# A change to a kernel

A Trainium2 kernel in raw Bass. Each change is traced through the code before it is run; then its result is given, and at the end why.

## The inputs

The reference program's inputs, by name, type and shape:

~~~text
x: float32 [32, 128, 128]
ctx_1024: float32 [32, 128, 128]
mask_BxS2_if1: int32 [32, 128]
L0_attn_W_in: float32 [128, 512]
L0_attn_conv_w: float32 [256, 1, 4]
L0_attn_conv_b: float32 [256]
L0_attn_W_x: float32 [256, 96]
L0_attn_W_dt: float32 [64, 256]
L0_attn_b_dt: float32 [256]
L0_attn_W_out: float32 [256, 128]
L0_attn_A_log: float32 [256, 16]
L0_attn_D: float32 [256]
L0_xattn_Wq: float32 [128, 128]
L0_xattn_Wk: float32 [128, 128]
L0_xattn_Wv: float32 [128, 128]
L0_xattn_Wo: float32 [128, 128]
L0_xattn_bo: float32 [128]
L0_ffn_gate_w: float32 [8, 128]
L0_ffn_w1: float32 [8, 512, 128]
L0_ffn_w2: float32 [8, 128, 512]
L0_ffn_w3: float32 [8, 512, 128]
~~~

## The kernel

This version passes the check below. Parts that the changes do not touch are left out, as marked.

~~~python
import concourse.bass as bass
from concourse import mybir
from contextlib import ExitStack
F32 = mybir.dt.float32
BF16 = mybir.dt.bfloat16
I32 = mybir.dt.int32
U32 = mybir.dt.uint32
ALU = mybir.AluOpType
ACT = mybir.ActivationFunctionType
AX = mybir.AxisListType
P = 128
B, L, D = 32, 128, 128
S = 4
G = B // S
T = S * L
DIN, NST, DTR, KCONV = 256, 16, 64, 4
H, HD = 16, 8
AHEAD = 3
E, F = 8, 512
FC = F // P
STRIDE = B * L + P
NT = (2 * B * L + E * (P - 1)) // P + 1
NT += -NT % 8
ROW = D + 2
EPS = 1e-5
NEG = -1e30
RESET = 1e25
ROUTER_LINKS, GAPS, CHOSEN = 24, 7, 11
def build(nc, a, out):
    ctx = ExitStack()
    with ctx:
        def sb(name, shape, dt=F32):
            return ctx.enter_context(nc.sbuf_tensor(name, shape, dt))
        def sem(name):
            return ctx.enter_context(nc.semaphore(name))
        ident = sb("ident", [P, P])
        identb = sb("identb", [P, P], BF16)
        w_in = sb("w_in", [P, 2 * DIN])
        w_conv = sb("w_conv", [P, KCONV, DIN])
        conv_b = sb("conv_b", [P, 2])
        w_dtl = sb("w_dtl", [P, 2, DTR])
        w_bc = sb("w_bc", [P, 2, 3, 2 * NST])
        w_dt = sb("w_dt", [DTR, DIN])
        b_dt = sb("b_dt", [P, 2])
        w_out = sb("w_out", [P, 2, D])
        a_log = sb("a_log", [P, 2, NST])
        a_neg = sb("a_neg", [P, 2, NST])
        d_col = sb("d_col", [P, 2])
        d_diag = sb("d_diag", [P, 2, P])
        sel32 = sb("sel32", [96, 2 * NST])
# ... lines 51 to 86 left out
        bu = scan[:, 0]
        hst = scan[:, 1]
        hc = sb("hc", [P, 3, 2, T])
        yg = zabs
        sx = sb("sx", [P, S, D])
        stats = sb("stats", [P, S, 6])
        mv = sb("mv", [P, S, 2])
        lnv = sb("lnv", [P, S])
        rstd = sb("rstd", [P, S])
        x1 = sb("x1", [P, S, D])
        x1b = sb("x1b", [P, S, D])
        cn = sb("cn", [P, S, D])
        cT = sb("cT", [P, T])
        rot = sb("rot", [P, 4, T])
        bc_rest = rot[0:96, 0, :]
        conv_taps = rot[:, 0:2, :].rearrange("p a t -> p (a t)").rearrange("p (k c) -> p k c", k=KCONV)
        qk = sb("qk", [P, 2, T])
        k_heads = scan[:, 0, 0:2].rearrange("p a b t -> p (a b) t")
        ao_own = scan[:, 1, 0].rearrange("p b (j q) -> p b j q", j=4)
        v = sb("v", [P, S, D])
        pad = sb("pad", [P, T])
        mbias = sb("mbias", [P, S, L], BF16)
        smax = sb("smax", [P, 2, H])
        nmax = sb("nmax", [P, 2, H])
        den = sb("den", [P, 2, H])
        prob = sb("prob", [P, 2, 4, 4, L])
        w2 = prob[:, :, :, :, :].rearrange("p a j c m -> p (a j) c m")
        pT = sb("pT", [P, 2, 4, L])
        rden = sb("rden", [P, 2, H])
        aoT = sb("aoT", [P, T])
        x1T = aoT
        x2 = sb("x2", [P, S, ROW])
        x2_all = sb("x2_all", [P, B, D])
        x2T = cT
        lg = sb("lg", [P, S, E])
        m8 = sb("m8", [P, S, 8])
        i8 = sb("i8", [P, S, 8], U32)
        idxf = sb("idxf", [P, S, 2])
        oh = sb("oh", [P, S, 2, E])
        ohb = sb("ohb", [P, S, E], BF16)
        lab = sb("lab", [P, S, E])
        fac = sb("fac", [P, S, 2, E])
        gap = sb("gap", [P, S, 2, E])
# ... lines 130 to 163 left out
        place = sb("place", [P, 8])
        dest = sb("dest", [P, 8], I32)
        yk = [x[:, :, :].rearrange("p k (s d) -> p (k s) d", s=S) for x in (du, u, sres, zabs)]
        acc = (sx, pT[:, 0])
        fstats = pT[:, 1, 0, 0:2 * S * 6].rearrange("p (b s k) -> p b s k", b=2, k=6)
        fmv = pT[:, 1, 1, 0:2 * S * 2].rearrange("p (b s k) -> p b s k", b=2, k=2)
        frstd = pT[:, 1, 2, 0:2 * S].rearrange("p (b s) -> p b s", b=2)
        fin = (x1, x1b)
        bank = [ctx.enter_context(nc.psum_tensor(f"bank{i}", [P, 512], F32)) for i in (0, 1)]
        quad = ctx.enter_context(nc.psum_tensor("quad", [P, 4, 512], F32))
        bank += [quad[:, i] for i in range(4)]
        pair = ctx.enter_context(nc.psum_tensor("pair", [P, 2, 512], F32))
        bank += [pair[:, i] for i in range(2)]
        bank = [b if i > 1 else b[:, :] for i, b in enumerate(bank)]
        y_ps = quad[:, 2:4]
        xg = nc.dram_tensor("xg", (E * STRIDE + P, ROW), F32, kind="Internal").ap()
        y2 = nc.dram_tensor("y2", (2 * B * L + (NT + 1) * P, D), F32, kind="Internal").ap()
        y2r = y2[0:2 * B * L, :].rearrange("(g s t k) d -> g t s (k d)", s=S, t=L, k=2)
        names = """passed w_load w_later w13_load pool_const dve_const act_const
        x_load ctx_load mask_load w2_load xT_ps xT_sb conv_ps res_ps u_sb sres_sb bc_ps dtl_ps bc_hi bc_res1 bc_mid_s bc3_sb dtl_sb
        z_ps zabs_sb zexp_sb softp delta_sb du_sb delta_set
        b_ps b_sb bu_sb a_ps h_sb c_ps hc_sb y_sum yg_sb o_ps
        ln_sum ln_stat ln_var ln_log ln_rstd x1_sb x1b_sb ln_part x1T_ps x1T_sb cT_ps cT_sb proj_ps v_ps v_sb rot_sb qk_sb k_heads_sb
        pad_sb mask_sb s_ps s_max s_neg p_sb rden_sb pn_sb pT_ps pT_sb pT3_sb pv_ps ao_own_sb aoT_sb wo_ps
        x2_sb x2T_ps x2T_sb lg_ps route gexp_sb rank_ps pos_sb scat x2_sent
        tail tail_store table_sb table_link
        xs_load0 xs_load1 xs_load2 xs_load3 xsT_ps xsT_sb up_ps silu_sb gate_sb gT_ps gT_sb y_ps_s y_sb place_sb dest_sb y_out0 y_out1 y_out2 y_out3
        yk_load0 yk_load1 yk_load2 yk_load3 acc_s f_sum f_stat f_var f_log f_rstd fin_sb fin_rest fin_store0 fin_store1""".split()
        s = {n: sem(n) for n in names}
        xr = a["x"].rearrange("(g s) t d -> g t s d", s=S)
        cr = a["ctx_1024"].rearrange("(g s) t d -> g t s d", s=S)
        mr = a["mask"].rearrange("(g t) -> g t", t=T)
        outr = out.rearrange("(g s) t d -> g t s d", s=S)
        block = ctx.enter_context(nc.Block())
        W_LOADS, W_LATER = [], []
        def load(dst, src):
            W_LOADS.append((dst, src))
        def load_later(dst, src):
            W_LATER.append((dst, src))
        load(w_in[:, :], a["W_in"])
        load(conv_taps, a["conv_w"].partition_broadcast(P))
        load(conv_b[:, :], a["conv_b"])
        load(w_dtl[:, :, :], a["W_x"][:, :, 0:DTR])
# ... lines 207 to 218 left out
        NW, NL = len(W_LOADS), len(W_LATER)
        def early(eng, which):
            for n in which.split():
                eng.sem_inc(s[n], 16 if n in ("fin_store0", "fin_store1") else 1)
        def plain(eng):
            eng.sem_inc(s["passed"], 1)
        @block.sync
        def _(sp):
# ... lines 227 to 232 left out
            def group_in(g, dst, src, count):
                sp.dma_start(dst[:, :, :], src[bass.ds(g, 1)].rearrange("g t s d -> (g t) s d")).then_inc(s[count], 16)
            def mask_in(g):
                sp.dma_start(mask_b[:, :], mr[bass.ds(g, 1)].rearrange("a t -> (a t)").partition_broadcast(P)).then_inc(s["mask_load"], 16)
# ... lines 237 to 240 left out
            with sp.Fori(0, G - 1) as g:
                sp.wait_ge(s["cT_ps"], g + 1)
                plain(sp)
                group_in(g + 1, cn, cr, "ctx_load")
                sp.wait_ge(s["ln_sum"], 1 + g * 2 + 1)
                plain(sp)
                group_in(g + 1, xn, xr, "x_load")
                sp.wait_ge(s["pad_sb"], 1 + g + 1)
                plain(sp)
                mask_in(g + 1)
            sp.wait_ge(s["pv_ps"], G * 4 * S)
# ... lines 252 to 260 left out
            def rows_in(j, b):
                r = sp.value_load(table[0:1, 1, bass.ds(j, 1)], min_val=0, max_val=E * STRIDE)
                sp.dma_start(xs[:, b, :], xg[bass.ds(r, P), :]).then_inc(s[f"xs_load{b}"], 16)
# ... lines 264 to 269 left out
            with sp.Fori(0, NT // 4) as it:
                for b in range(4):
                    j = it * 4 + b
                    sp.wait_ge(s["xsT_ps"], 1 + j + 4)
                    plain(sp)
                    sp.wait_ge(s["dest_sb"], j + 4)
                    plain(sp)
                    rows_in(j + 7, (b + 3) % 4)
            def results_in(g, b):
                sp.dma_start(yk[b].rearrange("p (s k) d -> p s (k d)", k=2), y2r[bass.ds(g, 1)].rearrange("g t s d -> (g t) s d")).then_inc(s[f"yk_load{b}"], 16)
            def store(g, b):
                for n in ("fin_sb", "fin_rest"):
                    sp.wait_ge(s[n], (g + 1) * (S // 2))
                    if not isinstance(g, int):
                        plain(sp)
                sp.dma_start(outr[bass.ds(g, 1)].rearrange("g t s d -> (g t) s d"), fin[b][:, :, :]).then_inc(s[f"fin_store{b}"], 16)
            for b in range(4):
# ... lines 287 to 298 left out
        def _(pool):
            g_ = nc.gpsimd
            early(pool, "pad_sb delta_sb bu_sb x2_sent")
            cs = [0]
            def link(ins):
                cs[0] += 1
                ins.then_inc(s["pool_const"], 1)
                pool.wait_ge(s["pool_const"], cs[0])
            link(g_.memset(ident[:, :], 0.0))
            link(g_.affine_select(out=ident[:, :], in_=ident[:, :], compare_op=ALU.not_equal, fill=1.0, base=0,
                                  pattern=[[-1, P]], channel_multiplier=1))
            link(g_.memset(causal[:, :], 0.0))
            link(g_.affine_select(out=causal[:, :], in_=causal[:, :], compare_op=ALU.is_ge, fill=NEG, base=0,
                                  pattern=[[-1, L]], channel_multiplier=1))
            link(g_.memset(ones_b[:, :], 1.0))
            link(g_.affine_select(out=tri[:, :], in_=ones_b[:, :], compare_op=ALU.is_gt, fill=0.0, base=0,
                                  pattern=[[1, P]], channel_multiplier=-1))
            link(g_.memset(zrow[:, :], 0.0))
            link(g_.iota(zrow[:, D:D + 1], pattern=[[1, 1]], base=2 * B * L, channel_multiplier=1, allow_small_or_imprecise_dtypes=True))
            link(g_.memset(zrow[:, D + 1:D + 2], -1.0))
            link(g_.memset(xT[:, :, :], 0.0))
            link(g_.memset(eps_col[:, :], EPS))
            link(g_.memset(one_col[:, :], 1.0))
            link(g_.memset(ones8[:, :], 1.0))
            link(g_.iota(iota8[:, :], pattern=[[1, E]], base=0, channel_multiplier=0, allow_small_or_imprecise_dtypes=True))
            link(g_.iota(base[:, :], pattern=[[STRIDE, E]], base=0, channel_multiplier=0, allow_small_or_imprecise_dtypes=True))
            link(g_.iota(erow[:, :], pattern=[[STRIDE, E]], base=0, channel_multiplier=0, allow_small_or_imprecise_dtypes=True))
            link(g_.iota(tok2[:, :], pattern=[[2 * L, S]], base=0, channel_multiplier=2, allow_small_or_imprecise_dtypes=True))
            link(g_.iota(k128[:, :], pattern=[[P, B]], base=0, channel_multiplier=0, allow_small_or_imprecise_dtypes=True))
            link(g_.iota(jrow[:, :], pattern=[[1, NT + 8]], base=0, channel_multiplier=0, allow_small_or_imprecise_dtypes=True))
            def work(g):
                pool.wait_ge(s["softp"], g + 1)
                pool.wait_ge(s["a_ps"], 1 + g * 2 * NST)
                g_.tensor_tensor(delta[:, :, :], zpos[:, :, :], zabs[:, :, :], ALU.add).then_inc(s["delta_sb"], 1)
                pool.wait_ge(s["delta_sb"], 1 + g + 1)
                g_.tensor_tensor(du[:, :, :], delta[:, :, :], u[:, :, :], ALU.mult).then_inc(s["du_sb"], 1)
                pool.wait_ge(s["du_sb"], g + 1)
                plain(pool)
                for h in range(2):
                    last = g_.memset(delta[:, h, :].rearrange("p (s t) -> p s t", s=S)[:, :, 0:1], RESET)
                    last.then_inc(s["delta_set"], 1)
                for n in range(NST):
                    pool.wait_ge(s["b_sb"], 1 + g * NST + n + 1)
                    pool.wait_ge(s["h_sb"], 1 + g * 2 * NST + max(0, 2 * n - 4))
                    g_.tensor_tensor(bu[:, n % 3], du[:, :, :], b_row[:, n % AHEAD, :].unsqueeze(1).broadcast_to((P, 2, T)),
                                     ALU.mult).then_inc(s["bu_sb"], 1)
                pool.wait_ge(s["mask_load"], g * 16 + 16)
                plain(pool)
                g_.tensor_scalar(pad[:, :], mask_b[:, :], 0.0, NEG, ALU.is_equal, ALU.mult).then_inc(s["pad_sb"], 1)
                pool.wait_ge(s["pad_sb"], 1 + g + 1)
                pool.wait_ge(s["s_ps"], 1 + g * 8)
                g_.tensor_tensor(mbias[:, :, :], pad[:, :].rearrange("p (s t) -> p s t", s=S),
                                 causal[:, :].unsqueeze(1).broadcast_to((P, S, L)), ALU.add).then_inc(s["mask_sb"], 1)
                for i in (1, 0):
                    pool.wait_ge(s["rot_sb"], g * 4 + 4 - 2 * i)
                    g_.tensor_tensor(qk[:, i, :], rot[:, 2 * i, :], rot[:, 2 * i + 1, :], ALU.add).then_inc(s["qk_sb"], 1)
                pool.wait_ge(s["x1_sb"], g * S + S)
                pool.wait_ge(s["ln_sum"], 1 + g * 2)
                g_.tensor_tensor(x1b[:, :, :], x1[:, :, :], bo_b[:, :].unsqueeze(1).broadcast_to((P, S, D)), ALU.add).then_inc(s["x1b_sb"], 1)
            def scatter(g):
                pool.wait_ge(s["pos_sb"], 1 + g + 1)
                plain(pool)
                for t in range(S):
                    for k in range(2):
                        pool.indirect_dma_start(xg[:, :], bass.IndirectOffsetOnAxis(ap=pos[:, t, k:k + 1], axis=0),
                                                x2[:, t, :], None).then_inc(s["scat"], 16)
                pool.wait_ge(s["scat"], (g + 1) * 2 * S * 16)
                pool.sem_inc(s["x2_sent"], 1)
# ... lines 367 to 372 left out
            with pool.Fori(0, NT // 8) as it:
                for b in range(8):
                    pool.wait_ge(s["y_sb"], 1 + it * 8 + b + 1)
                    plain(pool)
                    pool.indirect_dma_start(y2[:, :], bass.IndirectOffsetOnAxis(ap=dest[:, b:b + 1], axis=0),
                                            ys[:, b % 4, :], None).then_inc(s[f"y_out{b % 4}"], 16)
            with pool.Fori(0, G // 2) as it:
                for b in range(2):
                    pool.wait_ge(s["f_rstd"], 2 * it + b + 1)
                    plain(pool)
                    pool.wait_ge(s[f"fin_store{b}"], 16 + it * 16)
                    plain(pool)
                    for t in range(S // 2, S):
                        g_.tensor_scalar(fin[b][:, t, :], acc[b][:, t, :], fmv[:, b, t, 0:1], frstd[:, b, t:t + 1],
                                         ALU.subtract, ALU.mult).then_inc(s["fin_rest"], 1)
        @block.scalar
        def _(act):
            A = nc.scalar.activation
            early(act, "a_ps b_sb")
            for dst, src in W_LOADS[1::2]:
                act.dma_start(dst, src).then_inc(s["w_load"], 16)
# ... lines 394 to 397 left out
            def x_in(m):
                act.wait_ge(s["xT_ps"], m + 1)
                A(xT[:, :, KCONV - 1:], bank[7].rearrange("p (s t) -> p s t", s=S), ACT.Copy).then_inc(s["xT_sb"], 1)
            def silus(m):
                nc.scalar.preload_act_table_set("silu_and_others")
                for h in range(2):
                    act.wait_ge(s["conv_ps"], m * 2 + h + 1)
                    A(u[:, h, :], bank[h], ACT.Silu, bias=conv_b[:, h:h + 1]).then_inc(s["u_sb"], 1)
                for h in range(2):
                    act.wait_ge(s["res_ps"], m * 2 + h + 1)
                    A(sres[:, h, :], bank[6 + h], ACT.Silu).then_inc(s["sres_sb"], 1)
                nc.scalar.preload_act_table_set("natural_log_exp_and_others")
            def bc_hi(m):
                act.wait_ge(s["bc_ps"], m + 1)
                A(bc3[:, :], bank[0][0:96, :], ACT.Copy).then_inc(s["bc_hi"], 1)
                act.wait_ge(s["dtl_ps"], m + 1)
                A(dtl[:, :], bank[1][0:DTR, :], ACT.Copy).then_inc(s["dtl_sb"], 1)
            def bc_middle(m):
                act.wait_ge(s["bc_res1"], m + 1)
                A(bc_mid[:, :], bc_rest[:, :], ACT.Copy).then_inc(s["bc_mid_s"], 1)
            def step_parts(m, h):
                act.wait_ge(s["delta_sb"], 1 + m)
                act.wait_ge(s["z_ps"], m * 2 + h + 1)
                A(zabs[:, h, :], bank[1], ACT.Abs, bias=b_dt[:, h:h + 1]).then_inc(s["zabs_sb"], 1)
                A(zpos[:, h, :], bank[1], ACT.Relu, bias=b_dt[:, h:h + 1]).then_inc(s["zabs_sb"], 1)
            def step_exp(m):
                act.wait_ge(s["zabs_sb"], m * 4 + 4)
                A(zabs[:, :, :], zabs[:, :, :], ACT.Exp, scale=-1.0).then_inc(s["zexp_sb"], 1)
            def step_log(m):
                act.wait_ge(s["zexp_sb"], m + 1)
                A(zabs[:, :, :], zabs[:, :, :], ACT.Ln, bias=one_col[:, :]).then_inc(s["softp"], 1)
            def b_out(m, n):
                act.wait_ge(s["b_ps"], m * NST + n + 1)
                act.wait_ge(s["bu_sb"], 1 + m * NST + max(0, n - AHEAD + 1))
                A(b_row[:, n % AHEAD, :], bank[n % 2], ACT.Copy).then_inc(s["b_sb"], 1)
            def decay(m, n):
                for h in range(2):
                    act.wait_ge(s["h_sb"], 1 + m * 2 * NST + max(0, 2 * n + h - 1))
                    A(bank[6 + h], delta[:, h, :], ACT.Exp, scale=a_neg[:, h, n:n + 1]).then_inc(s["a_ps"], 1)
            def scan_start(m):
                for n in range(AHEAD - 1):
                    b_out(m, n)
                act.wait_ge(s["delta_set"], m * 2 + 2)
                decay(m, 0)
            def group(g, last):
                for n in range(1, NST):
                    decay(g, n)
                    if n + AHEAD - 1 < NST:
                        b_out(g, n + AHEAD - 1)
                def ln_scale(k):
                    act.wait_ge(s["ln_var"], g * 2 + k + 1)
                    A(lnv[:, :], mv[:, :, 1], ACT.Ln, bias=eps_col[:, :]).then_inc(s["ln_log"], 1)
                    act.wait_ge(s["ln_log"], g * 2 + k + 1)
                    A(rstd[:, :], lnv[:, :], ACT.Exp, scale=-0.5).then_inc(s["ln_rstd"], 1)
                def exps(t, k):
                    act.wait_ge(s["s_neg"], g * 8 + 2 * t + k + 1)
                    if t >= 2:
                        act.wait_ge(s["pT_ps"], g * 16 + 4 * (t - 2) + 2 * k + 2)
                    for h in range(8 * k, 8 * k + 8):
                        c, j = divmod(h, 4)
                        last = A(prob[:, t % 2, c, j, :], bank[2 + c][:, j * L:(j + 1) * L], ACT.Exp, bias=nmax[:, t % 2, h:h + 1],
                                 accum_out=den[:, t % 2, h:h + 1])
                    last.then_inc(s["p_sb"], 1)
                def pT_out(t, c):
                    act.wait_ge(s["pT_ps"], g * 16 + 4 * t + c + 1)
                    A(pT[:, c % 2], bank[6 + c % 2].rearrange("p (j q) -> p j q", j=4), ACT.Copy).then_inc(s["pT_sb"], 1)
                act.wait_ge(s["cT_ps"], g + 1)
                A(cT[:, :], bank[1], ACT.Copy).then_inc(s["cT_sb"], 1)
                ln_scale(0)
                act.wait_ge(s["x1T_ps"], g + 1)
                A(x1T[:, :], bank[0], ACT.Copy).then_inc(s["x1T_sb"], 1)
                if not last:
                    x_in(g + 1)
                act.wait_ge(s["v_ps"], g + 1)
                A(v[:, :, :], bank[6].rearrange("p (s d) -> p s d", s=S), ACT.Copy).then_inc(s["v_sb"], 1)
                if not last:
                    silus(g + 1)
                exps(0, 0)
                if not last:
                    bc_hi(g + 1)
                exps(0, 1)
                for t in range(S):
                    for k in range(2):
                        pT_out(t, 2 * k)
                        if k == 0:
                            pT_out(t, 1)
                        if t == 0 and not last:
                            step_parts(g + 1, k)
                            if k == 0:
                                bc_middle(g + 1)
                        if t + 1 < S:
                            exps(t + 1, k)
                        if t == 1 and not last:
                            (step_exp, step_log)[k](g + 1)
                ln_scale(1)
                if not last:
                    scan_start(g + 1)
                act.wait_ge(s["x2T_ps"], g + 1)
                A(x2T[:, :], bank[3], ACT.Copy).then_inc(s["x2T_sb"], 1)
                if not last:
                    b_out(g + 1, AHEAD - 1)
                act.wait_ge(s["route"], 1 + g * ROUTER_LINKS + GAPS)
                A(gexp[:, :, :, :], gap[:, :, :, :], ACT.Exp, scale=-1.0).then_inc(s["gexp_sb"], 1)
# ... lines 501 to 513 left out
            def x_out(j, b):
                act.wait_ge(s["xsT_ps"], 1 + j + 1)
                A(xsT[:, b, :], bank[7][:, b * P:(b + 1) * P], ACT.Copy).then_inc(s["xsT_sb"], 1)
            def silu(j, b):
                act.wait_ge(s["up_ps"], 1 + 2 * j + 1)
                A(sl[:, b, :], bank[b], ACT.Silu).then_inc(s["silu_sb"], 1)
# ... lines 520 to 526 left out
            with act.Fori(0, NT // 2) as it:
                for b in range(2):
                    j = it * 2 + b
                    act.wait_ge(s["gT_ps"], j + 1)
                    A(gT[:, b], bank[4 + b].rearrange("p (c n) -> p c n", c=FC), ACT.Copy).then_inc(s["gT_sb"], 1)
                    x_out(j + 3, 1 - b)
                    silu(j + 2, b)
# ... lines 534 to 543 left out
        def _(dve):
            v_ = nc.vector
            TT = v_.tensor_tensor
            early(dve, "ln_sum h_sb hc_sb acc_s route pos_sb gate_sb y_sb")
            dve.wait_ge(s["pool_const"], 19)
            v_.tensor_copy(identb[:, :], ident[:, :]).then_inc(s["dve_const"], 1)
# ... lines 550 to 552 left out
            v_.tensor_reduce(out=own[:, :], in_=hot[:, :].rearrange("p (c j) -> p j c", c=4), axis=AX.X, op=ALU.add).then_inc(s["dve_const"], 1)
            v_.tensor_copy(sel[:, :, :], sel32[:, :].unsqueeze(2).broadcast_to((96, 2 * NST, P))).then_inc(s["dve_const"], 1)
            dve.wait_ge(s["w_load"], 16 * NW)
            TT(w_conv[:, :, :], conv_taps, w_in[:, 0:DIN].unsqueeze(1).broadcast_to((P, KCONV, DIN)), ALU.mult).then_inc(s["dve_const"], 1)
            for h in range(2):
                last = v_.tensor_scalar(d_diag[:, h, :], ident[:, :], d_col[:, h:h + 1], None, ALU.mult)
            last.then_inc(s["dve_const"], 1)
            dve.wait_ge(s["act_const"], 1)
            v_.tensor_scalar(a_neg[:, :, :], a_neg[:, :, :], -1.0, None, ALU.mult).then_inc(s["dve_const"], 1)
            dve.wait_ge(s["dve_const"], 8)
            def layer_norm(src, res, dst, g, k, added=range(S)):
                r = slice(added[0], S)
                TT(sx[:, r, :], src[:, r, :], res[:, r, :], ALU.add).then_inc(s["ln_sum"], 1)
                dve.wait_ge(s["ln_sum"], 1 + g * 2 + k + 1)
                for t in added:
                    end = v_.bn_stats(stats[:, t, :], sx[:, t, :])
                end.then_inc(s["ln_stat"], 1)
                dve.wait_ge(s["ln_stat"], g * 2 + k + 1)
                plain(dve)
                for t in range(S):
                    end = v_.bn_aggr(mv[:, t, :], stats[:, t, :])
                end.then_inc(s["ln_var"], 1)
                dve.wait_ge(s["ln_rstd"], g * 2 + k + 1)
                for t in range(S):
                    v_.tensor_scalar(dst[:, t, 0:D], sx[:, t, :], mv[:, t, 0:1], rstd[:, t:t + 1], ALU.subtract, ALU.mult).then_inc(s[("x1_sb", "x2_sb")[k]], 1)
            def bc_residue(m):
                dve.wait_ge(s["bc_hi"], m + 1)
                TT(bc_rest[:, :], bank[0][0:96, :], bc3[:, :], ALU.subtract).then_inc(s["bc_res1"], 1)
            def bc_low(m):
                dve.wait_ge(s["bc_mid_s"], m + 1)
                TT(bc3[64:96, :], bc_rest[64:96, :], bc_mid[64:96, :], ALU.subtract).then_inc(s["bc3_sb"], 1)
                v_.tensor_copy(bc3[32:64, :], bc_mid[32:64, :]).then_inc(s["bc3_sb"], 1)
            def states(m, n):
                dve.wait_ge(s["hc_sb"], 1 + m * NST + max(0, n - 2))
                for h in range(2):
                    dve.wait_ge(s["a_ps"], 1 + m * 2 * NST + 2 * n + h + 1)
                    dve.wait_ge(s["bu_sb"], 1 + m * NST + n + 1)
                    v_.tensor_tensor_scan(hst[:, n % 3, h, :], bank[6 + h], bu[:, n % 3, h, :], 0.0, ALU.mult, ALU.add).then_inc(s["h_sb"], 1)
            def group(g, last):
                def times_c(n):
                    dve.wait_ge(s["h_sb"], 1 + g * 2 * NST + 2 * n + 2)
                    dve.wait_ge(s["c_ps"], g * NST + n + 1)
                    dve.wait_ge(s["y_sum"], 1 + g * NST + max(0, n - 2))
                    TT(hc[:, n % 3], hst[:, n % 3], bank[2 + n % 2].unsqueeze(1).broadcast_to((P, 2, T)), ALU.mult).then_inc(s["hc_sb"], 1)
                for n in range(2, NST):
                    times_c(n - 2)
                    states(g, n)
                times_c(NST - 2)
                times_c(NST - 1)
                dve.wait_ge(s["y_sum"], 1 + g * NST + NST)
                dve.wait_ge(s["sres_sb"], g * 2 + 2)
                TT(yg[:, :, :], y_ps, sres[:, :, :], ALU.mult).then_inc(s["yg_sb"], 1)
                dve.wait_ge(s["o_ps"], g + 1)
                layer_norm(bank[0].rearrange("p (s d) -> p s d", s=S), xn, x1, g, 0)
                for n, i in enumerate((2, 3, 0, 1)):
                    bk = 2 + i
                    dve.wait_ge(s["proj_ps"], g * 4 + n + 1)
                    TT(rot[:, i, :].rearrange("p (s t) -> p s t", s=S), bank[bk].rearrange("p (s t) -> p s t", s=S),
                       rope[:, i, :].unsqueeze(1).broadcast_to((P, S, L)), ALU.mult).then_inc(s["rot_sb"], 1)
                dve.wait_ge(s["qk_sb"], g * 2 + 2)
                for j in range(4):
                    v_.tensor_scalar(k_heads[:, j, :], qk[:, 1, :], own[:, j:j + 1], None, ALU.mult).then_inc(s["k_heads_sb"], 1)
                def maxima(t, k):
                    sc = quad[:, 2 * k:2 * k + 2].rearrange("p c (j m) -> p (c j) m", j=4)
                    hs = slice(8 * k, 8 * k + 8)
                    dve.wait_ge(s["s_ps"], 1 + g * 8 + 2 * t + k + 1)
                    v_.tensor_reduce(out=smax[:, t % 2, hs], in_=sc, axis=AX.X, op=ALU.max).then_inc(s["s_max"], 1)
                    dve.wait_ge(s["s_max"], g * 8 + 2 * t + k + 1)
                    v_.tensor_scalar(nmax[:, t % 2, hs], smax[:, t % 2, hs], -1.0, None, ALU.mult).then_inc(s["s_neg"], 1)
                def normed(t, k):
                    hs = slice(8 * k, 8 * k + 8)
                    dve.wait_ge(s["p_sb"], g * 8 + 2 * t + k + 1)
                    v_.reciprocal(rden[:, t % 2, hs], den[:, t % 2, hs]).then_inc(s["rden_sb"], 1)
                    dve.wait_ge(s["rden_sb"], g * 8 + 2 * t + k + 1)
                    pr = prob[:, t % 2, 2 * k:2 * k + 2].rearrange("p c j m -> p (c j) m")
                    TT(pr, pr, rden[:, t % 2, hs].unsqueeze(2).broadcast_to((P, 8, L)), ALU.mult).then_inc(s["pn_sb"], 1)
                def pT_out(t):
                    dve.wait_ge(s["pT_ps"], g * 16 + 4 * t + 4)
                    v_.tensor_copy(pT[:, 1], bank[7].rearrange("p (j q) -> p j q", j=4)).then_inc(s["pT3_sb"], 1)
                def own_heads(t):
                    dve.wait_ge(s["pv_ps"], g * 4 * S + 4 * t + 4)
                    TT(ao_own[:, t % 2], bank[t % 2].rearrange("p (j q) -> p j q", j=4), own[:, :].unsqueeze(2).broadcast_to((P, 4, L)),
                       ALU.mult).then_inc(s["ao_own_sb"], 1)
                    dve.wait_ge(s["ao_own_sb"], g * S + t + 1)
                    v_.tensor_reduce(out=aoT[:, t * L:(t + 1) * L], in_=ao_own[:, t % 2].rearrange("p j q -> p q j"), axis=AX.X,
                                     op=ALU.add).then_inc(s["aoT_sb"], 1)
                for k in range(2):
                    maxima(0, k)
                if not last:
                    bc_residue(g + 1)
                for k in range(2):
                    normed(0, k)
                for t in range(S):
                    if t + 1 < S:
# ... lines 647 to 651 left out
                        normed(t + 1, 0)
                        if t == 0 and not last:
                            bc_low(g + 1)
                        normed(t + 1, 1)
# ... lines 656 to 660 left out
                dve.wait_ge(s["ln_part"], g + 1)
                plain(dve)
                for t in range(S - 1):
                    v_.bn_stats(stats[:, t, :], sx[:, t, :])
# ... lines 665 to 669 left out
                def step(ins, wait=True):
                    c[0] += 1
                    ins.then_inc(s["route"], 1)
                    if wait:
                        dve.wait_ge(s["route"], 1 + g * ROUTER_LINKS + c[0])
                def both(x):
                    return x.unsqueeze(2).broadcast_to((P, S, 2, E))
                dve.wait_ge(s["x2_sb"], g * S + S)
                step(v_.tensor_copy(x2_all[:, bass.ds(g * S, S), :], x2[:, :, 0:D]), False)
# ... lines 679 to 731 left out
            def tlink(ins):
                k[0] += 1
                ins.then_inc(s["table_link"], 1)
                dve.wait_ge(s["table_link"], k[0])
# ... lines 736 to 751 left out
            def gate(j, b):
                dve.wait_ge(s["up_ps"], 1 + 2 * j + 2)
                dve.wait_ge(s["silu_sb"], j + 1)
                TT(gg[:, b, :], sl[:, b, :], bank[2 + b], ALU.mult).then_inc(s["gate_sb"], 1)
            def destinations(j, load, turn, slot):
                dve.wait_ge(s[f"xs_load{load}"], turn * 16 + 16)
                second = xs[:, load, D + 1:D + 2]
                v_.tensor_scalar(spare[:, slot:slot + 1], second, 0.0, j128[:, bass.ds(j, 1)], ALU.is_lt, ALU.mult)
                v_.scalar_tensor_tensor(place[:, slot:slot + 1], second, t_e[:, bass.ds(j, 1)], xs[:, load, D:D + 1],
                                        ALU.is_equal, ALU.add).then_inc(s["place_sb"], 1)
                dve.wait_ge(s["place_sb"], j + 1)
                TT(dest[:, slot:slot + 1], spare[:, slot:slot + 1], place[:, slot:slot + 1], ALU.add).then_inc(s["dest_sb"], 1)
            def eight_tiles(it):
                for b in range(8):
                    j = it * 8 + b
                    gate(j + 2, b % 2)
                    dve.wait_ge(s["y_ps_s"], j + 1)
                    if not (isinstance(it, int) and b < 4):
                        dve.wait_ge(s[f"y_out{b % 4}"], (2 * it + b // 4) * 16)
                    v_.tensor_copy(ys[:, b % 4, :], bank[6][:, b % 2 * P:(b % 2 + 1) * P]).then_inc(s["y_sb"], 1)
                    destinations(j + 3, (b + 3) % 4, 2 * it + (b + 3) // 4, (b + 3) % 8)
# ... lines 773 to 779 left out
            def combine(g, load, turn):
                b = load % 2
                dve.wait_ge(s[f"yk_load{load}"], (turn + 1) * 16)
                if not (isinstance(g, int) and g < 2):
                    dve.wait_ge(s["fin_sb"], (g - 1) * (S // 2))
                    dve.wait_ge(s["fin_rest"], (g - 1) * (S // 2))
                for k in range(2):
                    for t in range(S):
                        src = x2_all[:, bass.ds(g * S + t, 1), :].rearrange("p a d -> p (a d)") if k == 0 else acc[b][:, t, :]
                        v_.scalar_tensor_tensor(acc[b][:, t, :], yk[load][:, 2 * t + k, :],
                                                gates_all[:, bass.ds(g * S + t, 1), k], src, ALU.mult, ALU.add).then_inc(s["acc_s"], 1)
                    dve.wait_ge(s["acc_s"], 1 + g * 2 * S + (k + 1) * S)
                for t in range(S):
                    end = v_.bn_stats(fstats[:, b, t, :], acc[b][:, t, :])
                end.then_inc(s["f_stat"], 1)
                dve.wait_ge(s["f_stat"], g + 1)
                plain(dve)
                for t in range(S):
                    end = v_.bn_aggr(fmv[:, b, t, :], fstats[:, b, t, :])
                end.then_inc(s["f_var"], 1)
            def last_norm(g, b, turn):
                dve.wait_ge(s["f_rstd"], g + 1)
                dve.wait_ge(s[f"fin_store{b}"], 16 + turn * 16)
                for t in range(S // 2):
                    v_.tensor_scalar(fin[b][:, t, :], acc[b][:, t, :], fmv[:, b, t, 0:1], frstd[:, b, t:t + 1],
                                     ALU.subtract, ALU.mult).then_inc(s["fin_sb"], 1)
            def four_groups(it, first=False):
                for b in range(4):
                    combine(4 * it + b, b, it)
                    if not (first and b == 0):
                        last_norm(4 * it + b - 1, (b + 1) % 2, 2 * it + (b - 1) // 2)
            four_groups(0, True)
# ... lines 812 to 815 left out
        def _(pe):
            MM = nc.tensor.matmul
            TR = nc.tensor.transpose
            early(pe, "s_ps xsT_ps up_ps y_sum")
            pe.wait_ge(s["w_load"], 16 * NW)
            pe.wait_ge(s["dve_const"], 8)
            def x_t(m):
                pe.wait_ge(s["x_load"], m * 16 + 16)
                for t in range(S):
                    last = TR(bank[7][:, t * L:(t + 1) * L], xn[:, t, :], ident[:, :])
                last.then_inc(s["xT_ps"], 1)
            def conv(m):
                pe.wait_ge(s["xT_sb"], m + 1)
                for h in range(2):
                    for k in range(KCONV):
                        last = MM(bank[h].rearrange("p (s t) -> p s t", s=S), w_conv[:, k, h * P:(h + 1) * P], xT[:, :, k:k + L],
                                  start=(k == 0), stop=(k == KCONV - 1))
                    last.then_inc(s["conv_ps"], 1)
            def res(m):
                for h in range(2):
                    MM(bank[6 + h].rearrange("p (s t) -> p s t", s=S), w_in[:, DIN + h * P:DIN + (h + 1) * P], xT[:, :, KCONV - 1:],
                       start=True, stop=True).then_inc(s["res_ps"], 1)
            def bc_dtl(m):
                pe.wait_ge(s["u_sb"], m * 2 + 2)
                for h in range(2):
                    last = MM(bank[0][0:96, :], w_bc[:, h].rearrange("p r n -> p (r n)"), u[:, h, :], start=(h == 0), stop=(h == 1))
                last.then_inc(s["bc_ps"], 1)
                for h in range(2):
                    last = MM(bank[1][0:DTR, :], w_dtl[:, h, :], u[:, h, :], start=(h == 0), stop=(h == 1))
                last.then_inc(s["dtl_ps"], 1)
            def steps(m, h):
                pe.wait_ge(s["dtl_sb"], m + 1)
                if h:
                    pe.wait_ge(s["zabs_sb"], m * 4 + 2)
                MM(bank[1], w_dt[:, h * P:(h + 1) * P], dtl[:, :], start=True, stop=True).then_inc(s["z_ps"], 1)
            def row_b(m, n):
                pe.wait_ge(s["b_sb"], 1 + m * NST + max(0, n - 1))
                MM(bank[n % 2], sel[:, n, :], bc3[:, :], start=True, stop=True).then_inc(s["b_ps"], 1)
            def scan_start(m):
                pe.wait_ge(s["bc3_sb"], m * 2 + 2)
                row_b(m, 0)
                row_b(m, 1)
                for h in range(2):
                    MM(bank[4 + h], d_diag[:, h, :], u[:, h, :], start=True, stop=False, skip_group_check=True)
            def group(g, final):
                def row_c(n):
                    pe.wait_ge(s["hc_sb"], 1 + g * NST + max(0, n - 1))
                    MM(bank[2 + n % 2], sel[:, NST + n, :], bc3[:, :], start=True, stop=True).then_inc(s["c_ps"], 1)
                pe.wait_ge(s["pos_sb"], 1 + g)
                row_c(0)
                row_c(1)
                for n in range(NST):
                    if n + AHEAD + 1 < NST:
                        row_b(g, n + AHEAD + 1)
                    if n + 2 < NST:
                        row_c(n + 2)
                    pe.wait_ge(s["hc_sb"], 1 + g * NST + n + 1)
                    for h in range(2):
                        last = MM(bank[4 + h], ident[:, :], hc[:, n % 3, h, :], start=False, stop=(n == NST - 1), skip_group_check=True)
                    last.then_inc(s["y_sum"], 1)
                pe.wait_ge(s["yg_sb"], g + 1)
                for t in range(S):
                    for h in range(2):
                        last = MM(bank[0][:, t * D:(t + 1) * D], yg[:, h, t * L:(t + 1) * L], w_out[:, h, :], start=(h == 0), stop=(h == 1))
                last.then_inc(s["o_ps"], 1)
                pe.wait_ge(s["ctx_load"], g * 16 + 16)
                for t in range(S):
                    last = TR(bank[1][:, t * L:(t + 1) * L], cn[:, t, :], ident[:, :])
                last.then_inc(s["cT_ps"], 1)
                pe.wait_ge(s["cT_sb"], g + 1)
                MM(bank[4], wkT[:, :], cT[:, :], start=True, stop=True).then_inc(s["proj_ps"], 1)
                MM(bank[5], wkrT[:, :], cT[:, :], start=True, stop=True).then_inc(s["proj_ps"], 1)
                for t in range(S):
                    last = MM(bank[6][:, t * D:(t + 1) * D], cT[:, t * L:(t + 1) * L], wvT[:, :], start=True, stop=True)
                last.then_inc(s["v_ps"], 1)
                pe.wait_ge(s["x1_sb"], g * S + S)
                for t in range(S):
                    last = TR(bank[0][:, t * L:(t + 1) * L], x1[:, t, :], ident[:, :])
                last.then_inc(s["x1T_ps"], 1)
                if not final:
                    x_t(g + 1)
                pe.wait_ge(s["x1T_sb"], g + 1)
                MM(bank[2], wqT[:, :], x1T[:, :], start=True, stop=True).then_inc(s["proj_ps"], 1)
                MM(bank[3], wqrT[:, :], x1T[:, :], start=True, stop=True).then_inc(s["proj_ps"], 1)
                if not final:
                    conv(g + 1)
                    pe.wait_ge(s["v_sb"], g + 1)
# ... lines 903 to 905 left out
                def scores(t, k):
                    if t:
                        pe.wait_ge(s["p_sb"], g * 8 + 2 * (t - 1) + k + 1)
                    for c in (2 * k, 2 * k + 1):
                        o = bank[2 + c].rearrange("p (j m) -> p j m", j=4)
                        MM(o, identb[:, :], mbias[:, t, :].unsqueeze(1).broadcast_to((P, 4, L)), start=True, stop=False)
                        r = slice(32 * c, 32 * c + 32)
                        last = MM(o, qk[r, 0, t * L:(t + 1) * L], k_heads[r, :, t * L:(t + 1) * L], start=False, stop=True)
                    last.then_inc(s["s_ps"], 1)
                def head_t(t, c):
                    pe.wait_ge(s["pn_sb"], g * 8 + 2 * t + c // 2 + 1)
                    if c == 1 and t:
                        pe.wait_ge(s["pT3_sb"], g * S + t)
                    elif c != 1 and (c or t):
                        pe.wait_ge(s["pT_sb"], g * 12 + 3 * t + (0, 0, 1, 2)[c])
                    for j in range(4):
                        last = TR(bank[6 + c % 2][:, j * L:(j + 1) * L], prob[:, t % 2, c, j, :], ident[:, :])
                    last.then_inc(s["pT_ps"], 1)
                def head_v(t, c):
                    if c == 3:
                        pe.wait_ge(s["pT3_sb"], g * S + t + 1)
                    else:
                        pe.wait_ge(s["pT_sb"], g * 12 + 3 * t + c + 1)
                    if c == 0 and t >= 2:
                        pe.wait_ge(s["ao_own_sb"], g * S + t - 1)
                    r = slice(32 * c, 32 * c + 32)
                    MM(bank[t % 2][r, :], v[:, t, r], pT[:, c % 2].rearrange("p j q -> p (j q)"), start=True, stop=True).then_inc(s["pv_ps"], 1)
                def out_proj(ts, b):
                    pe.wait_ge(s["aoT_sb"], g * S + ts[-1] + 1)
                    for t in ts:
                        last = MM(bank[b][:, t * D:(t + 1) * D], aoT[:, t * L:(t + 1) * L], woT[:, :], start=True, stop=True)
                    last.then_inc(s["wo_ps"], 1)
                pe.wait_ge(s["k_heads_sb"], g * 4 + 4)
                scores(0, 0)
                scores(0, 1)
                if not final:
                    bc_dtl(g + 1)
                    pe.wait_ge(s["sres_sb"], g * 2 + 4)
                pe.wait_ge(s["v_sb"], g + 1)
                for t in range(S):
# ... lines 946 to 948 left out
                    head_t(t, 1)
                    if t == 0 and not final:
                        steps(g + 1, 0)
                        pe.wait_ge(s["bc_res1"], g + 2)
# ... lines 953 to 1003 left out
            def rows_t(j, b, turn, load):
                pe.wait_ge(s[f"xs_load{load}"], turn * 16 + 16)
                pe.wait_ge(s["xsT_sb"], j)
                TR(bank[7][:, b * P:(b + 1) * P], xs[:, load, 0:D], ident[:, :]).then_inc(s["xsT_ps"], 1)
            def up(j, b):
                e = pe.value_load(table[0:1, 0, bass.ds(j, 1)], min_val=0, max_val=E - 1)
                pe.wait_ge(s["xsT_sb"], j + 1)
                MM(bank[b], xsT[:, b, :], w1[:, bass.ds(e, 1), :].rearrange("p a f -> p (a f)"), start=True, stop=True).then_inc(s["up_ps"], 1)
                MM(bank[2 + b], xsT[:, b, :], w3[:, bass.ds(e, 1), :].rearrange("p a f -> p (a f)"), start=True, stop=True).then_inc(s["up_ps"], 1)
            def gated_t(j, b):
                pe.wait_ge(s["gate_sb"], 1 + j + 1)
                for c in range(FC):
                    last = TR(bank[4 + b][:, c * P:(c + 1) * P], gg[:, b, c * P:(c + 1) * P], ident[:, :])
                last.then_inc(s["gT_ps"], 1)
            def down(j, b):
                e = pe.value_load(table[0:1, 0, bass.ds(j, 1)], min_val=0, max_val=E - 1)
                pe.wait_ge(s["gT_sb"], j + 1)
                pe.wait_ge(s["y_sb"], 1 + j)
                for c in range(FC):
                    last = MM(bank[6][:, b * P:(b + 1) * P], gT[:, b, c, :], w2[:, bass.ds(e, 1), c, :].rearrange("p a d -> p (a d)"),
                              start=(c == 0), stop=(c == FC - 1))
                last.then_inc(s["y_ps_s"], 1)
# ... lines 1026 to 1041 left out
def kernel(**inputs):
# ... lines 1043 to 1048 left out
    def halves(w):
        return c(np.moveaxis(w.reshape((2, 128) + w.shape[1:]), 0, 1))
# ... lines 1051 to 1053 left out
    cos = np.repeat(np.tile(np.cos(ang).T, (H, 1)), 2, axis=0)
    sin = np.repeat(np.tile(np.sin(ang).T, (H, 1)), 2, axis=0)
# ... lines 1056 to 1070 left out
    aps = {k: nc.dram_tensor(f"in_{k}", v.shape, mb.dt.from_np(v.dtype), kind="ExternalInput").ap() for k, v in arrays.items()}
    o = nc.dram_tensor("out_0", (B, L, D), mb.dt.float32, kind="ExternalOutput").ap()
# ... lines 1073 to 1076 left out
~~~

## The check

Each version is built for the chip and then run in the instruction-level simulator with its race detector on. The run must end, and the outputs must be finite and agree with the reference within bounds. A version can fail by a data race, a semaphore race, a deadlock, NaN or inf, wrong values, a read of memory that it has not written, or a refusal by the build. The simulator fills memory that was never written with NaN and refuses most reads of bytes that still belong to an earlier tile.

## Change 1, to the kernel above

~~~diff
--- before.py
+++ after.py
@@ -26,6 +26,12 @@
 NEG = -1e30
 RESET = 1e25
 ROUTER_LINKS, GAPS, CHOSEN = 24, 7, 11
+ON_POOL = (1, 5, 9, 13)
+NDVE = NST - len(ON_POOL)
+def by_dve(n):
+    return sum(i not in ON_POOL for i in range(n + 1))
+def by_pool(n):
+    return sum(i in ON_POOL for i in range(n + 1))
 def build(nc, a, out):
     ctx = ExitStack()
     with ctx:
@@ -105,6 +111,7 @@
         ao_own = scan[:, 1, 0].rearrange("p b (j q) -> p b j q", j=4)
         v = sb("v", [P, S, D])
         pad = sb("pad", [P, T])
+        c_row = pad
         mbias = sb("mbias", [P, S, L], BF16)
         smax = sb("smax", [P, 2, H])
         nmax = sb("nmax", [P, 2, H])
@@ -182,7 +189,7 @@
         names = """passed w_load w_later w13_load pool_const dve_const act_const
         x_load ctx_load mask_load w2_load xT_ps xT_sb conv_ps res_ps u_sb sres_sb bc_ps dtl_ps bc_hi bc_res1 bc_mid_s bc3_sb dtl_sb
         z_ps zabs_sb zexp_sb softp delta_sb du_sb delta_set
-        b_ps b_sb bu_sb a_ps h_sb c_ps hc_sb y_sum yg_sb o_ps
+        b_ps b_sb bu_sb a_ps h_sb c_ps c_sb hc_sb hcp_sb y_sum yg_sb o_ps
         ln_sum ln_stat ln_var ln_log ln_rstd x1_sb x1b_sb ln_part x1T_ps x1T_sb cT_ps cT_sb proj_ps v_ps v_sb rot_sb qk_sb k_heads_sb
         pad_sb mask_sb s_ps s_max s_neg p_sb rden_sb pn_sb pT_ps pT_sb pT3_sb pv_ps ao_own_sb aoT_sb wo_ps
         x2_sb x2T_ps x2T_sb lg_ps route gexp_sb rank_ps pos_sb scat x2_sent
@@ -326,6 +333,12 @@
             link(g_.iota(tok2[:, :], pattern=[[2 * L, S]], base=0, channel_multiplier=2, allow_small_or_imprecise_dtypes=True))
             link(g_.iota(k128[:, :], pattern=[[P, B]], base=0, channel_multiplier=0, allow_small_or_imprecise_dtypes=True))
             link(g_.iota(jrow[:, :], pattern=[[1, NT + 8]], base=0, channel_multiplier=0, allow_small_or_imprecise_dtypes=True))
+            def times_c(g, n):
+                pool.wait_ge(s["h_sb"], 1 + g * 2 * NST + 2 * n + 2)
+                pool.wait_ge(s["c_sb"], g * len(ON_POOL) + by_pool(n))
+                pool.wait_ge(s["y_sum"], 1 + g * NST + max(0, n - 2))
+                g_.tensor_tensor(hc[:, n % 3], hst[:, n % 3], c_row[:, :].unsqueeze(1).broadcast_to((P, 2, T)),
+                                 ALU.mult).then_inc(s["hcp_sb"], 1)
             def work(g):
                 pool.wait_ge(s["softp"], g + 1)
                 pool.wait_ge(s["a_ps"], 1 + g * 2 * NST)
@@ -342,6 +355,8 @@
                     pool.wait_ge(s["h_sb"], 1 + g * 2 * NST + max(0, 2 * n - 4))
                     g_.tensor_tensor(bu[:, n % 3], du[:, :, :], b_row[:, n % AHEAD, :].unsqueeze(1).broadcast_to((P, 2, T)),
                                      ALU.mult).then_inc(s["bu_sb"], 1)
+                    if n - 3 in ON_POOL:
+                        times_c(g, n - 3)
                 pool.wait_ge(s["mask_load"], g * 16 + 16)
                 plain(pool)
                 g_.tensor_scalar(pad[:, :], mask_b[:, :], 0.0, NEG, ALU.is_equal, ALU.mult).then_inc(s["pad_sb"], 1)
@@ -440,7 +455,14 @@
                 act.wait_ge(s["delta_set"], m * 2 + 2)
                 decay(m, 0)
             def group(g, last):
+                def c_out(n):
+                    act.wait_ge(s["c_ps"], g * NST + n + 1)
+                    if by_pool(n) > 1:
+                        act.wait_ge(s["hcp_sb"], g * len(ON_POOL) + by_pool(n) - 1)
+                    A(c_row[:, :], bank[2 + n % 2], ACT.Copy).then_inc(s["c_sb"], 1)
                 for n in range(1, NST):
+                    if n - 1 in ON_POOL:
+                        c_out(n - 1)
                     decay(g, n)
                     if n + AHEAD - 1 < NST:
                         b_out(g, n + AHEAD - 1)
@@ -583,7 +605,10 @@
                 TT(bc3[64:96, :], bc_rest[64:96, :], bc_mid[64:96, :], ALU.subtract).then_inc(s["bc3_sb"], 1)
                 v_.tensor_copy(bc3[32:64, :], bc_mid[32:64, :]).then_inc(s["bc3_sb"], 1)
             def states(m, n):
-                dve.wait_ge(s["hc_sb"], 1 + m * NST + max(0, n - 2))
+                if n >= 3 and n - 3 in ON_POOL:
+                    dve.wait_ge(s["hcp_sb"], m * len(ON_POOL) + by_pool(n - 3))
+                else:
+                    dve.wait_ge(s["hc_sb"], 1 + m * NDVE + by_dve(n - 3))
                 for h in range(2):
                     dve.wait_ge(s["a_ps"], 1 + m * 2 * NST + 2 * n + h + 1)
                     dve.wait_ge(s["bu_sb"], 1 + m * NST + n + 1)
@@ -595,7 +620,8 @@
                     dve.wait_ge(s["y_sum"], 1 + g * NST + max(0, n - 2))
                     TT(hc[:, n % 3], hst[:, n % 3], bank[2 + n % 2].unsqueeze(1).broadcast_to((P, 2, T)), ALU.mult).then_inc(s["hc_sb"], 1)
                 for n in range(2, NST):
-                    times_c(n - 2)
+                    if n - 2 not in ON_POOL:
+                        times_c(n - 2)
                     states(g, n)
                 times_c(NST - 2)
                 times_c(NST - 1)
@@ -859,7 +885,10 @@
                     MM(bank[4 + h], d_diag[:, h, :], u[:, h, :], start=True, stop=False, skip_group_check=True)
             def group(g, final):
                 def row_c(n):
-                    pe.wait_ge(s["hc_sb"], 1 + g * NST + max(0, n - 1))
+                    if n >= 2 and n - 2 in ON_POOL:
+                        pe.wait_ge(s["c_sb"], g * len(ON_POOL) + by_pool(n - 2))
+                    else:
+                        pe.wait_ge(s["hc_sb"], 1 + g * NDVE + by_dve(n - 2))
                     MM(bank[2 + n % 2], sel[:, NST + n, :], bc3[:, :], start=True, stop=True).then_inc(s["c_ps"], 1)
                 pe.wait_ge(s["pos_sb"], 1 + g)
                 row_c(0)
@@ -869,7 +898,10 @@
                         row_b(g, n + AHEAD + 1)
                     if n + 2 < NST:
                         row_c(n + 2)
-                    pe.wait_ge(s["hc_sb"], 1 + g * NST + n + 1)
+                    if n in ON_POOL:
+                        pe.wait_ge(s["hcp_sb"], g * len(ON_POOL) + by_pool(n))
+                    else:
+                        pe.wait_ge(s["hc_sb"], 1 + g * NDVE + by_dve(n))
                     for h in range(2):
                         last = MM(bank[4 + h], ident[:, :], hc[:, n % 3, h, :], start=False, stop=(n == NST - 1), skip_group_check=True)
                     last.then_inc(s["y_sum"], 1)
~~~

### Trace

1. The diff, hunk by hunk.
 - Constants: `ON_POOL = (1, 5, 9, 13)`, `NDVE` = 12, and the counters `by_dve` and `by_pool`.
 - `c_row = pad`: a second name for the [128, 512] fp32 SBUF buffer `pad`.
 - Semaphores `c_sb` and `hcp_sb` are added; no `early` list changes.
 - Pool: `times_c(g, n)` reads `hst[:, n % 3]` and `c_row`, and writes `hc[:, n % 3]`. It is called in the `bu` loop where `n - 3 in ON_POOL`.
 - ACT: `c_out(n)` copies bank 2 + n % 2 to `c_row`, placed before `decay(g, n + 1)`.
 - DVE `states`: the `hc_sb` wait splits into `hcp_sb` or a rescaled `hc_sb`.
 - DVE group loop: `times_c(n - 2)` is skipped for indices in `ON_POOL`.
 - PE `row_c`: the wait splits into `c_sb` or `hc_sb`.
 - PE sum: the wait splits into `hcp_sb` or `hc_sb`.

2. Counters. `by_dve(-1)` is 0, `by_dve(0)` = 1, `by_dve(15)` = 12; `by_pool(1)` = 1, `by_pool(5)` = 2, `by_pool(9)` = 3, `by_pool(13)` = 4. `hc_sb` starts at 1 from DVE's `early`, and its waits carry the `1 +`. `c_sb` and `hcp_sb` start at 0, and their waits carry none. The offsets agree.

3. Legality. Pool's operands `hst`, `c_row` and `hc` are all SBUF. The Trainium skill's PSUM page bars GpSimd from PSUM, and the ACT copy out of bank 2 + n % 2 is what respects that. Bank 3 serves all four moved indices, as they are odd. Only the 512 fp32 columns of one bank are copied, and `c_row` has 512 columns. No buffer grows.

4. First trip, g = 0, n = 1. PE issues `row_c(1)` into bank 3. ACT at loop n = 2 runs `c_out(1)`: `c_ps >= 2`, with no `hcp_sb` wait as `by_pool(1)` is 1. Pool at n = 4 issues `bu` 4, then `times_c(0, 1)`: `h_sb >= 5`, `c_sb >= 1`, `y_sum >= 1`. It raises `hcp_sb` to 1. DVE `states(0, 4)` waits for `hcp_sb >= 1` before overwriting `hst` slot 1. PE `row_c(3)` waits `c_sb >= 1` before reusing bank 3. PE's sum for n = 1 waits `hcp_sb >= 1`. All of these are met.

5. Middle trip, n = 5. `c_out(5)` waits `hcp_sb >= 1`, so Pool has read the old `c_row` first. Pool at n = 8 waits `h_sb >= 13`, which is the end of `states(5)`, and `states(5)` needs only `bu` 5. `times_c(5)` then needs `c_sb >= 2`. Its `y_sum >= 4` covers the sum over n = 2, the last reader of `hc` slot 2. No cycle appears. The trip for n = 9 runs alike at Pool n = 12 and leaves `hcp_sb` at 3.

6. Last trip, n = 13. Does Pool ever compute it? The loop is `for n in range(NST):`, so n ends at 15, and `if n - 3 in ON_POOL:` would need n = 16. The next line after the loop is `pool.wait_ge(s["mask_load"], g * 16 + 16)`. `times_c(0, 13)` is therefore never issued. DVE at n = 15 tests `n - 2 not in ON_POOL` with 13 and skips it as well. Nobody writes `hc` for n = 13, and `hcp_sb` stays at 3 in group 0. PE's sum for n = 13 waits `hcp_sb` for 0 + 4, which cannot be met: DVE then stands on `y_sum >= 17`, and Pool later stands on `rot_sb`. A hang follows on every schedule.

7. Is anything met before that hang? The missing call also carried the only Pool wait on the fourth `c_sb`. ACT still issues `c_out(13)` at its n = 14: it waits `c_ps >= 14` and `hcp_sb >= 3`, then writes `c_row`. `c_ps` 14 comes from `row_c(13)`, issued by PE in its n = 11 trip after `hc_sb >= 1 + by_dve(11)` = 10, so it is reached. The write takes place.

8. Pool, after `bu` 15, executes `g_.tensor_scalar(pad[:, :], mask_b[:, :], ...)`, writing the same bytes. What orders it with `c_out(13)`? Its waits before that are the following.
 - `b_sb >= 17`: the last needed `b_out(15)`, issued by ACT at n = 13, ahead of `c_out(13)`.
 - `h_sb >= 27`: `states(12)`, which requires `a_ps` for `decay(12)`, also ahead of `c_out(13)`.
 - `c_sb >= 3` from `times_c(9)`, which is `c_out(9)`.
 - `mask_load >= 16`: a DMA of the mask.

 None needs `c_out(13)`. In the other direction, `c_out(13)` waits only for `hcp_sb >= 3`, from Pool n = 12, and for `c_ps`; PE's waits up to there reach Pool through `bu` and `hcp_sb` values and earlier ones, none past the pad write. ACT and Pool thus both write `pad` with nothing between them. Pool's `mbias` read of `pad` is equally unordered with ACT's write.

9. Can the hang prevent one of the two writes? PE's block is at the sum for n = 13, after `row_c(13)`. Pool needs only `states(12)` and `b_out(15)` for `bu` 15: `states(12)` waits `hcp_sb >= 3`, met; `b_ps` 16 is issued by PE at n = 11. The mask wait shows no dependence on this scan. So both writes happen in group 0 before everything stops.

10. Remaining places. PE `row_c(15)` waits `c_sb >= 4`, met by `c_out(13)`, so it issues before the hang. DVE `times_c(14)` needs `y_sum >= 13` and `times_c(15)` needs 14, and both are reached after the sum over n = 12. Reuse of `pad` as `c_row` in a second group would rest on the attention chain of the earlier group, part of which is left out; that point is never reached.

11. Weighing. Two faults follow from the same absent call at index 13. The hang is certain, at PE's `hcp_sb >= 4`. The unordered pair on `pad`/`c_row` is also present on every schedule, and both of its accesses execute before the queues run dry. A detector that goes by ordering should report the pair first; should it miss the pair, the run ends in deadlock. The forecast is a data race on `pad`, with the hang close behind.

Verdict before the run: it fails with a data race (chance of passing: 2 in 100).

### Result

The version failed with a data race.

~~~text
RaceCondition: Single-core race (core 0)
WRITE(pad) without proper synchronization with prior op WRITE(pad) which is Activation instruction #68, but this WRITE is only synchronized with Activation instructions through #67.
Prior Instruction I-1211 : ACT Activation wait:S[hcp_sb]>=R[Activation_tmp_1208] out=[dt.float32@pad_set:[[512, 128], [1, 512]]] in=[dt.float32@quad_set+512:[[2048, 128], [1, 512]], 0, 1, 0] func=ActivationFunctionType.Copy  update:S[c_sb]++1
Current Instruction I-610 :  PL TensorScalarPtr out=[dt.float32@pad_set:[[512, 128], [1, 512]]] in=[dt.int32@mask_b_set:[[512, 128], [1, 512]], 0, -1000000000000000000000000000000] op0=AluOpType.is_equal reverse0=False op1=AluOpType.mult reverse1=False apply_transpose=False is_tensor_scalar_addr=False is_scalar_tensor_tensor=False is_tensor_tensor_scan=False negate_second_output=False  update:S[pad_sb]++1
~~~

## Trying a fix

Step 8 found this: Pool's `pad` write I-610 is ordered only through Activation #67, while `c_out(13)` is #68, I-1211, writing `c_row`. Step 6 names the absent call. The repair issues `times_c(g, 13)` after `bu` 15 and awaits its completion before `pad` is rewritten.

~~~diff
--- before.py
+++ after.py
@@ -358,4 +358,9 @@
                     if n - 3 in ON_POOL:
                         times_c(g, n - 3)
+                for n in range(NST - 3, NST):
+                    if n in ON_POOL:
+                        times_c(g, n)
+                pool.wait_ge(s["hcp_sb"], (g + 1) * len(ON_POOL))
+                plain(pool)
                 pool.wait_ge(s["mask_load"], g * 16 + 16)
                 plain(pool)
~~~

The call waits for `c_sb` 4 and raises `hcp_sb` to 4, so both the race and the hang at PE's sum close. Its inputs need only `states(13)`, `c_out(13)` and the sum over n = 10, so no cycle appears. The added `hcp_sb` wait also completes Pool's read of `c_row`. The remaining risk is `c_out(1)` of the next group against the `mbias` read, which likely rests on a left-out `mask_sb` wait. Chance of passing: 86 in 100.

The patched version passed the check.

The run confirms that the race is gone and that the scan no longer hangs; the patched version was not run on a chip. The patch cures the fault and keeps all four moved indices on Pool. The added `hcp_sb` wait and its `plain(pool)` were not tested alone, so their need is not proven. The forecast guessed at a left-out `mask_sb` wait; the pass shows no fault there.

## Why change 1 failed

The rule is the message's: an earlier write must be ordered before a later one on the same bytes. Before the change the printed lines had Pool alone writing `pad`, so no order against ACT was needed; `c_row = pad` made a second writer. The passing run bears out that the absent call for index 13 carried both the missing order and the fourth `hcp_sb`.

On a chip (not run) engines are unsynchronized, says the Trainium skill, so mask and C row can overwrite each other; PE would also wait for ever on `hcp_sb >= 4`.

The trace in hindsight. Step 8 decided it: the listed Pool waits stop at `b_out(15)` and `states(12)`. Its list is not complete: it leaves out, among others, `y_sum >= 8` from `times_c(9)`, which does not need `c_out(13)` either. Step 6 found the missing call.

Step 5 has a false phrase: "`states(5)` needs only `bu` 5". `states(5)` also waits `hc_sb >= 3` and `a_ps` 12 and 13; the no-cycle finding is unaffected, and the patched version ran to its end.

Step 9's remark on the mask wait rests on left-out lines, where the first mask load is likely issued; the message shows the pad write was reached. The first result settles that the race is reported before the hang. The hang itself, certain from the printed code, was not run to.

To carry over. When work at index n is issued a fixed lag later inside a loop over n, check that the last indices are still issued after the loop, and which waits vanish with a missing call, above all where its operand shares bytes with a later write.
